# A change to a kernel

A Trainium2 kernel in raw Bass. Each change is traced through the code before it is run; then its result is given, and at the end why.

## The inputs

From the reference program:

~~~python
kernel_name = 'mk_seq_postln_d1_jaxref_r8_310f0e'
~~~

The reference program's inputs, by name, type and shape:

~~~text
L0_attn_x: float32 [16, 512, 128]
L0_attn_Wq: float32 [128, 128]
L0_attn_Wk: float32 [128, 128]
L0_attn_Wv: float32 [128, 128]
L0_attn_Wo: float32 [128, 128]
L0_attn_G1: float32 [128, 8]
L0_attn_G2: float32 [8, 128]
L0_attn_gamma: float32 [128]
L0_attn_beta: float32 [128]
L0_attn_theta: float32 [16, 1, 8]
L0_ffn_router_w: float32 [8, 128]
L0_ffn_rg: float32 [8, 128, 512]
L0_ffn_ru: float32 [8, 128, 512]
L0_ffn_rd: float32 [8, 512, 128]
L0_ffn_sg: float32 [128, 1024]
L0_ffn_su: float32 [128, 1024]
L0_ffn_sd: float32 [1024, 128]
~~~

## The kernel

This version passes the check below. Parts that the changes do not touch are left out, as marked.

~~~python
import concourse.bass as bass
from concourse import mybir
from contextlib import ExitStack
f32 = mybir.dt.float32
f32r = mybir.dt.float32r
bf16 = mybir.dt.bfloat16
i32 = mybir.dt.int32
u32 = mybir.dt.uint32
ALU = mybir.AluOpType
ACT = mybir.ActivationFunctionType
AX = mybir.AxisListType
P = 128
D = 128
B, S = 16, 512
NC = S // P
T = 64
NS = S // T - 1
H, HD = 16, 8
E, FR, FS = 8, 512, 1024
CAP = int(1.25 * B * S / E)
SLOTS = E * CAP
RW = D + 3
NT = B * S
NOWHERE = 4.0 * NT
CT = CAP // P
LATE = 3
NB = 6
DIRECT = 10
# ... lines 29 to 36 left out
def build(nc, x, wqk, wvg, g1t, g2, wo, gamma, beta, theta, rwt, rg, ru, rd, sg, su, sd, out):
# ... lines 38 to 40 left out
    with ctx:
        def sb(name, shape, dt=f32):
            return ctx.enter_context(nc.sbuf_tensor(name, shape, dt))
        def sem(name):
            return ctx.enter_context(nc.semaphore(name))
        xg_d = nc.dram_tensor("dispatched_rows", [SLOTS, RW], f32, kind="Internal").ap()
# ... lines 47 to 49 left out
        ident = sb("ident", [P, P])
        causal = sb("causal", [P, T])
        before = sb("before", [P, P], bf16)
# ... lines 53 to 61 left out
        empty = sb("empty", [P, CT * RW])
# ... lines 63 to 65 left out
        COARSE, FINE = S // 32, 32
        PARTS = 2 * (COARSE + FINE)
# ... lines 68 to 77 left out
        xin = sb("xin", [P, 2, NC, D])
        xb = sb("xb", [P, 2, NC, D])
        xhi = xgT_hi[:, 1, 0:2 * S].rearrange("p (i n) -> p i n", i=2)
        xlo = xgT_lo[:, 1, 0:2 * S].rearrange("p (i n) -> p i n", i=2)
        sq = sb("sq", [P, 2, S])
        QT = sb("QT", [P, 2, 2, 2, 2 * P])
        KT = sb("KT", [P, 2, 2, S])
# ... lines 85 to 87 left out
        VP = sb("VP", [P, 2, NC, 512])
# ... lines 89 to 99 left out
        s1 = sb("s1", [P, NC, D])
        before_f, g1t_s, g2_s = wv[:, 0], s1[0:8, 0], s1[0:8, 1]
        x1 = sb("x1", [P, 2, NC, RW])
        x1T = sb("x1T", [P, S])
# ... lines 104 to 148 left out
        x1t = sb("x1t", [P, 2, NC, D])
# ... lines 150 to 157 left out
        EB2 = ctx.enter_context(nc.psum_tensor("energy_banks", [P, 2, 512], f32))
        EG2 = ctx.enter_context(nc.psum_tensor("energy_and_gate_banks", [P, 2, 512], f32))
        banks = [ctx.enter_context(nc.psum_tensor(f"bank{i}", [P, 512], f32)) for i in range(4)]
        PB, OB, SBK, GB, UB = banks[0:2], EG2[:, 0], banks[2], EG2[:, 1], banks[3]
# ... lines 162 to 165 left out
        pe_xT = sem("x_transposed")
        pe_qk = sem("qk_projected")
        pe_vg = sem("vg_projected")
# ... lines 169 to 173 left out
        pe_x1T = sem("x1_transposed")
# ... lines 175 to 179 left out
        a_x1h = sem("x1hi_ready"); v_x1l = sem("x1lo_ready"); a_sf = sem("shared_silu"); v_h = sem("shared_hidden"); v_xs = sem("shared_added")
        pe_pos = sem("positions")
        a_xhi = sem("xhi_ready"); a_silu = sem("silu_ready"); a_v = sem("v_ready"); a_th = sem("gate_ready")
        a_kt = sem("kt_ready"); a_out = sem("out_copied"); a_x1T = sem("x1T_ready"); a_tw = sem("route_tanh")
        v_xlo = sem("xlo_ready"); v_qk = sem("qk_turned"); v_mask = sem("energies_masked"); v_S = sem("state_masked")
        v_y = sem("gated"); v_bn = sem("stats"); v_ag = sem("moments"); v_ve = sem("variance_eps"); v_ln = sem("ln_steps")
        v_x1 = sem("x1_ready"); v_lg = sem("logits_copied"); v_rt = sem("route_steps"); v_M = sem("choices_ready")
        v_gap = sem("gap_ready"); v_slot = sem("slots_ready"); v_pos = sem("positions_read")
# ... lines 188 to 195 stand in the diff
        e_w = sem("e_weights_split"); s_ld = sem("shared_loaded"); sd_ld = sem("shared_down_loaded_again"); s_w = sem("shared_split")
        e_ix = sem("e_goal_steps"); e_goal = sem("e_goals")
# ... lines 198 to 203 left out
        def need(eng, s, value):
            if value > 0:
                eng.wait_ge(s, value)
        def last(n):
            return min(n, B - 1)
# ... lines 209 to 213 left out
        def shared_turn(b):
            if 2 <= b < DIRECT + 2:
                return b - 2
# ... lines 217 to 222 stand in the diff
            rows = slice(16 * h, 16 * h + 16)
            eng.dma_start(QM[rows, g2, :, :, h % 2].rearrange("p t c n -> p (t c) n"),
                          QT[rows, par, g2].rearrange("p t (c n) -> p (t c) n", c=2)).then_inc(loaded, 16)
        products = KT[:, 0].rearrange("p i (a b) -> p i a b", b=FINE)
        coarse = [sines[:, i, 0:2 * COARSE].rearrange("p (t a) -> p t a", t=2).unsqueeze(3).broadcast_to([P, 2, COARSE, FINE])
                  for i in (0, 1)]
        fine = [sines[:, i, 2 * COARSE:PARTS].rearrange("p (t b) -> p t b", t=2).unsqueeze(2).broadcast_to([P, 2, COARSE, FINE])
# ... lines 230 to 239 left out
        def masks_before_spare(b, k):
            if b == DIRECT + 2:
                return 8 * b + (3, 5)[k]
# ... lines 243 to 248 stand in the diff
            return SBK[:, P:P + 8 * NC]
        def stage2(eng, step):
# ... lines 251 to 257 left out
        SPARE, RELOADED, AGAIN = DIRECT, DIRECT + 1, DIRECT + 2
# ... lines 259 to 269 left out
        def _(sp):
# ... lines 271 to 291 left out
            xg_r = xg_d.rearrange("(e p j) d -> e p j d", e=E, p=P)
            def step(b, par):
# ... lines 294 to 315 left out
                if within(b, -1, 14):
# ... lines 317 to 319 left out
                    for g2 in (0, 1):
                        need(sp, pe_E, 8 * b + 4 * g2 + 4)
                        for h in range(4 if b == -1 else 8):
                            q_by_head(sp, 1 - par, g2, h, g_qm[g2])
                if b == B:
                    sp.wait_ge(pe_av, 4 * B)
                    keep_sum(SPARE, DIRECT)
                    sp.dma_start(sd_s, sd.rearrange("(f p) d -> p f d", p=P)).then_inc(sd_ld, 16)
# ... lines 328 to 334 stand in the diff
                    keep_sum(AGAIN, B - 2)
# ... lines 336 to 348 left out
            def load_x1(n):
                need(sp, m_x1T, n - 2)
                sp.dma_start(x1t[:, 1 - n % 2].rearrange("p c d -> p (c d)"), x1_d[n - 1]).then_inc(m_x1[1 - n % 2], 16)
# ... lines 352 to 376 left out
        def _(gp):
# ... lines 378 to 417 left out
            g.iota(x1[:, 1, :, D], [[1, NC]], base=-S, channel_multiplier=NC,
# ... lines 419 to 422 left out
            g.tensor_tensor(wqk_lo, sq[:, 0], wqk_hi.bitcast(f32), ALU.subtract).then_inc(v_wq, 1)
# ... lines 424 to 432 stand in the diff
            gp.wait_ge(v_qk, 2)
            for g2 in (0, 1):
                for h in range(4, 8):
                    q_by_head(gp, 0, g2, h, g_q0[g2])
            xg_r = xg_d.rearrange("(e p j) d -> e p (j d)", e=E, p=P)
            gp.wait_ge(ld_w, 4 * 16)
            def step(b, par):
                f = b + 1
                def first_rstd(n):
# ... lines 442 to 463 stand in the diff
                    need(gp, pe_S, NS * b + 4)
                    dispatch(b - 1, (1, 2, 3))
                    first_rstd(b)
                    need(gp, pe_S, NS * b + 6)
                    dispatch(b - 1, (4, 5, 6, 7))
# ... lines 469 to 500 left out
                elif b == B - 1:
# ... lines 502 to 507 left out
                    need(gp, pe_S, NS * b + 4)
                    dispatch(b - 1, (4, 5))
                    first_rstd(b)
                    need(gp, pe_av, 4 * b + 2)
                    dispatch(b - 1, (6,))
                    need(gp, pe_S, NS * b + 6)
# ... lines 514 to 519 stand in the diff
                                    ALU.pow).then_inc(g_r2, 1)
                if within(b, -1, 14):
                    need(gp, ld_x, 16 * (f + 1))
                    need(gp, v_ln, 8 * (f - 1))
                    g.tensor_tensor(xb[:, 1 - par], xin[:, 1 - par], bet[:].unsqueeze(1).broadcast_to([P, NC, D]),
                                    ALU.add).then_inc(g_xb, 1)
                if b == 0:
                    gp.wait_ge(s_ld, 48)
                    for i in range(3):
                        hi, lo = (ws_hi[:, i], ws_lo[:, i]) if i < 2 else (flat(sd_hi), flat(sd_lo))
                        g.tensor_copy(hi, sraw[i]).then_inc(s_w, 1)
# ... lines 531 to 537 stand in the diff
            def split(k, kp):
                for i in (0, 1):
# ... lines 540 to 542 left out
                    g.tensor_tensor(we_lo[:, kp, i], wraw[:, kp, i], we_hi[:, kp, i].bitcast(f32),
                                    ALU.subtract).then_inc(e_w, 1)
# ... lines 545 to 547 left out
            def step(e, par):
# ... lines 549 to 552 left out
                for n, (t0, cnt) in enumerate(GROUPS):
                    need(gp, e_y, 3 * e + n + 1)
                    for t in range(t0, t0 + cnt):
                        g.indirect_dma_start(out=sum_d, out_offset=bass.IndirectOffsetOnAxis(ap=goal_i[:, par, t:t + 1], axis=0),
                                             in_=ye[:, par, t, :], in_offset=None, bounds_check=NT - 1,
                                             oob_is_err=False, compute_op=ALU.add).then_inc(e_sc[par], 16)
# ... lines 559 to 569 left out
        def _(act):
# ... lines 571 to 578 left out
            def silu(f, par, i):
                need(act, pe_qk, 4 * f + i + 1)
                need(act, v_qk, 4 * f + i - 1)
                if f == 0 and i == 0:
                    act.wait_ge(v_wq, 1)
                a.activation(sq[:, i % 2], PB[i % 2][:], ACT.Silu).then_inc(a_silu, 1)
# ... lines 585 to 606 left out
            def hidden_hi(b, f, q=None):
                q = shared_turn(b) if q is None else q
                if q is not None:
# ... lines 610 to 613 left out
                    a.activation(hs_hi[:, f], sf[:, n % SF], ACT.Copy).then_inc(a_hh, 1)
            def copy_down(q):
                need(act, pe_dn, q + 1)
                need(act, pe_dT, q)
                a.activation(down_T(q), UB[:], ACT.Copy).then_inc(a_dT, 1)
# ... lines 619 to 628 stand in the diff
                def rows_hi():
                    need(act, a_x1T, b - 1)
                    a.activation(xhi[:, 1], x1T[:], ACT.Copy).then_inc(a_x1h, 1)
                def keys_by_token():
                    for i in (0, 1):
                        need(act, pe_kt, 2 * f + i + 1)
                        need(act, pe_S, NS * (f - 1))
                        a.activation(Kt[:, fp, 2 * i:2 * i + 2], PB[i][:].rearrange("p (c n) -> p c n", c=2),
                                     ACT.Copy).then_inc(a_kt, 1)
                def opening():
                    input_hi()
                    clear(q_space[:, 0:16 * P], 16 * P).then_inc(z_qm, 1)
                    act.wait_ge(v_ang, 1)
                    a.activation(sines[:], sines[:], ACT.Sin).then_inc(c_sin, 1)
                    act.wait_ge(ld_g, 3 * 16)
                    act.wait_ge(c_g, 1)
# ... lines 645 to 660 stand in the diff
                    silu(f, fp, 0)
                    if b == 0:
                        silu(f, fp, 1)
                    copy_out(b, 0, par)
                    if b > 0:
                        silu(f, fp, 1)
# ... lines 667 to 669 left out
                    if b == 0:
                        act.wait_ge(c_pool, 23)
                        a.activation(before[:], before_f, ACT.Copy).then_inc(a_bf, 1)
# ... lines 673 to 760 left out
                def last_block():
                    s0, s1 = spare_turn(b, 0), spare_turn(b, 1)
# ... lines 763 to 782 left out
            def second_choice(b, par):
                need(act, v_gap, b - 1)
                a.activation(x1[:, par, :, D + 2], gapr[:], ACT.Tanh, scale=0.5).then_inc(a_tw, 1)
# ... lines 786 to 789 left out
            def spread_silu(r, f):
                n = 8 * r + f
                need(act, pe_gt, n + 1)
                need(act, v_h, n - 1)
                if r == RELOADED and f == 0:
                    need(act, v_hl, 8 * RELOADED)
                a.activation(sf[:, f % 2], (GB[:], EB2[:, 0])[f % 2], ACT.Silu).then_inc(a_sf, 1)
            copy_down(SPARE)
            copy_out(B - 1, 3, 1)
# ... lines 799 to 819 stand in the diff
                need(act, m_x1T, n)
                a.activation(x1T[:], PB[1][:], ACT.Copy).then_inc(m_a, 1)
                need(act, m_a, n)
                need(act, pe_up, 8 * r)
                a.activation(xhi[:, 1], x1T[:], ACT.Copy).then_inc(a_x1h, 1)
            def step(e, par):
                def split(k, kp, groups):
                    for i in groups:
# ... lines 828 to 831 left out
                        a.activation(xgT_hi[:, kp, P * t0:P * (t0 + n)], PB[(3 * kp + i) % 2][:, 0:P * n],
                                     ACT.Copy).then_inc(e_hi, 1)
# ... lines 834 to 884 left out
        def _(dve):
# ... lines 886 to 888 left out
            def link(ins):
                n_c[0] += 1
                ins.then_inc(c_dve, 1)
                dve.wait_ge(c_dve, n_c[0])
# ... lines 893 to 907 left out
            link(v.tensor_scalar(turns[:], turns[:], MAGIC, None, ALU.subtract))
            for k, part in enumerate(TWO_PI):
                link(v.scalar_tensor_tensor(sines[:], turns[:], -part, angles if k == 0 else sines[:], ALU.mult, ALU.add))
            link(v.scalar_tensor_tensor(sines[:], shift_by[:], 6.283185307179586, sines[:], ALU.mult, ALU.add))
            v.tensor_scalar(sines[:], sines[:], PI_IN, -PI_IN, ALU.min, ALU.max).then_inc(v_ang, 1)
            dve.wait_ge(a_xhi, 1)
# ... lines 914 to 921 stand in the diff
                need(dve, a_silu, 4 * f + i + 1)
                need(dve, pe_av, 4 * (f - 1))
                if i < 2:
                    need(dve, g_qm[1], loads_of_q(f - 2))
                    if f == 2:
                        need(dve, g_q0[1], P // 2)
# ... lines 928 to 930 left out
                v.tensor_tensor(dst, activated, angles, ALU.mult).then_inc(v_qk, 1)
            def mask(b, par, c):
                if within(b, 0, B - 1):
                    need(dve, pe_av, 4 * b + c - 1)
                    for i in (0, 1):
                        need(dve, pe_E, 8 * b + 2 * c + i + 1)
                        v.tensor_tensor(EM[:, c % 2, i].rearrange("p (r h) n -> p r h n", r=2),
                                        (EG2, EB2)[i][:, :, 0:4 * T].rearrange("p r (h n) -> p r h n", h=4),
                                        causal[:].unsqueeze(1).unsqueeze(1).broadcast_to([P, 2, 4, T]), ALU.mult).then_inc(v_mask, 1)
            def mask_state(b, k):
                if within(b, 0, B - 1) and k < NS:
                    need(dve, pe_S, NS * b + k + 1)
                    need(dve, pe_av, 4 * (b - 1) + (k + 1) // 2 + 1)
                    v.tensor_tensor(SM[:, k], SBK[:, 0:128], headmask[:].rearrange("p t n -> p (t n)"),
                                    ALU.mult).then_inc(v_S, 1)
            def shared_add(q, rows, bank=UB):
                if q <= SPARE:
                    need(dve, pe_dT, q + 1)
# ... lines 949 to 954 stand in the diff
                if q is not None:
                    n = 8 * q + f
                    need(dve, a_sf, n + 1)
                    need(dve, pe_up, n + 1)
                    v.tensor_tensor(sf[:, n % SF], sf[:, n % SF], UB[:], ALU.mult).then_inc(v_h, 1)
            def hidden_lo(b, f, q=None):
                q = shared_turn(b) if q is None else q
                if q is not None:
                    n = 8 * q + f
                    need(dve, a_hh, n + 1)
                    v.tensor_tensor(hs_lo[f], sf[:, n % SF], hs_hi[:, f].bitcast(f32), ALU.subtract).then_inc(v_hl, 1)
            def moments(src, dst, n, s_bn, s_ag):
# ... lines 967 to 970 left out
                    v.bn_aggr(dst[:, c], st[:, c]).then_inc(s_ag, 1)
# ... lines 972 to 978 stand in the diff
                                    ALU.subtract, ALU.mult).then_inc(v_x1, 1)
                v.tensor_scalar(x1[:, buf, :, D], x1[:, buf, :, D], 2.0 * S, None, ALU.add).then_inc(v_tok, 1)
            def gate_norm(b):
                need(dve, pe_wo, b)
                need(dve, a_th, 2 * b)
                v.scalar_tensor_tensor(y2[:].rearrange("p c d -> p (c d)"), th[:, (b - 1) % 2], 1.0, PB[0][:], ALU.add,
                                       ALU.mult).then_inc(v_y, 1)
            def gate_moments(b):
                need(dve, v_y, b)
                moments(y2, mv, 2 * (b - 1), v_bn, v_ag)
                v.tensor_scalar(ve[:], mv[:, :, 1], 4 * EPS, None, ALU.add).then_inc(v_ve, 1)
            def centre(b):
                for c in range(NC):
                    v.scalar_tensor_tensor(wv[:, c], y2[:, c], mv[:, c, 0:1], gam[:], ALU.subtract,
                                           ALU.mult).then_inc(v_ln, 1)
            def add_input(b):
                need(dve, v_ln, 8 * (b - 1) + 4)
                need(dve, g_xb, b)
                need(dve, g_r1, b)
                for c in range(NC):
                    v.scalar_tensor_tensor(s1[:, c], wv[:, c], rs[:, c:c + 1], xb[:, (b - 1) % 2, c], ALU.mult,
                                           ALU.add).then_inc(v_ln, 1)
            def second_moments(b):
                need(dve, v_ln, 8 * b)
                moments(s1, mv2, 2 * (b - 1) + 1, v_bn, v_ag)
                v.tensor_scalar(vq[:, 0], mv2[:, :, 1], EPS, None, ALU.add).then_inc(v_M2, 1)
            def mean_square(b):
                need(dve, v_M2, 3 * (b - 1) + 1)
                v.reciprocal(vq[:, 1], vq[:, 0]).then_inc(v_M2, 1)
                need(dve, v_M2, 3 * (b - 1) + 2)
                v.tensor_tensor(vq[:, 1], vq[:, 1], mv2[:, :, 1], ALU.mult).then_inc(v_M2, 1)
                need(dve, v_M2, 3 * (b - 1) + 3)
                v.tensor_scalar(vq[:, 1], vq[:, 1], EPS_RMS, None, ALU.add).then_inc(v_ve, 1)
            def copy_logits(b):
                need(dve, pe_lg, b - 1)
                v.tensor_copy(lg[:].rearrange("p c e -> p (c e)"), PB[1][:, 0:8 * NC]).then_inc(v_lg, 1)
            def two_best(b):
                R = 9 * (b - 2)
                need(dve, v_lg, b - 1)
                for c in range(NC):
                    v.max(m8[:, c], lg[:, c]).then_inc(v_rt, 1)
                need(dve, v_rt, R + 4)
                for c in range(NC):
                    v.max_index(ix8[:, c], m8[:, c], lg[:, c]).then_inc(v_rt, 1)
            def choices(b, par):
                R = 9 * (b - 2)
                v.tensor_tensor(gap[:], m8[:, :, 0], m8[:, :, 1], ALU.subtract).then_inc(v_rt, 1)
                need(dve, v_rt, R + 9)
                v.tensor_tensor(gapr[:], gap[:], rr[:, par, 1], ALU.mult).then_inc(v_gap, 1)
                v.tensor_copy(ixf[:].rearrange("p k c -> p c k"), ix8[:, :, 0:2]).then_inc(v_M, 1)
                need(dve, v_M, 6 * (b - 2) + 1)
                v.tensor_tensor(oh[:], iota8[:], ixf[:].rearrange("p k c -> p (k c)").unsqueeze(2).broadcast_to([P, 2 * NC, 8]),
                                ALU.is_equal).then_inc(v_M, 1)
                need(dve, v_M, 6 * (b - 2) + 2)
                v.tensor_tensor(mb[:], oh[:, 0:NC], oh[:, NC:2 * NC], ALU.add).then_inc(v_M, 1)
            def read_positions(b):
                need(dve, pe_pos, b - 1)
                posb = position_bank(b).rearrange("p (c e) -> p c e", c=NC)
                v.tensor_scalar(over[:], posb, float(CAP), FAR, ALU.is_ge, ALU.mult).then_inc(v_P, 1)
                v.tensor_tensor(slotv[:], posb, eoff[:], ALU.add).then_inc(v_pos, 1)
            def slots(b, par):
                v.tensor_reduce(seen_f[:], mb[:].rearrange("p c e -> p e c"), AX.X, ALU.add).then_inc(v_P, 1)
                need(dve, v_P, 4 * (b - 2) + 2)
                need(dve, v_pos, b + 1)
                v.tensor_tensor(slotv[:], slotv[:], over[:], ALU.add).then_inc(v_P, 1)
                v.tensor_tensor(seen[:], seen[:], seen_f[:], ALU.add).then_inc(v_M, 1)
                need(dve, v_P, 4 * (b - 2) + 3)
                v.tensor_copy(x1[:, par, :, D + 1], ixf[:, 0]).then_inc(v_e0, 1)
                for k in (0, 1):
                    v.tensor_tensor(pick[:, NC * k:NC * (k + 1)], oh[:, NC * k:NC * (k + 1)], slotv[:],
                                    ALU.mult).then_inc(v_M, 1)
                need(dve, v_M, 6 * (b - 2) + 6)
                v.tensor_reduce(slotf[:], pick[:], AX.X, ALU.add).then_inc(v_P, 1)
                need(dve, v_P, 4 * (b - 2) + 4)
                v.tensor_scalar(slot[:, par], slotf[:], float(SLOTS), None, ALU.min).then_inc(v_slot, 1)
            def step(b, par):
# ... lines 1055 to 1079 stand in the diff
                    if back:
                        gate_norm(b)
                    mask_state(b, 2)
                    mask(b, par, 1)
                    mask_state(b, 3)
# ... lines 1085 to 1151 left out
                def with_spare_pairs():
                    s0, s1 = spare_turn(b, 0), spare_turn(b, 1)
                    mask_state(b, 0)
                    if b == DIRECT + 2:
# ... lines 1156 to 1176 left out
                        two_best(b)
                        mask(b, par, 2)
                        mask_state(b, 5)
                        turn(f, fp, 2)
                        turn(f, fp, 3)
# ... lines 1182 to 1196 stand in the diff
                        scale_x1(b - 1, par)
                        mask_state(b, 2)
                        shared_hidden(b, s0, SPARE)
                        turn(f, fp, 0)
                        mask(b, par, 1)
# ... lines 1202 to 1209 left out
                        mask(b, par, 2)
                        mask_state(b, 5)
                        centre(b)
                        add_input(b)
                        two_best(b)
# ... lines 1215 to 1229 stand in the diff
                    shared_hidden(b, s0, SPARE)
                    scale_x1(b - 1, par)
                    mask_state(b, 2)
                    gate_norm(b)
                    shared_hidden(b, s1, SPARE)
# ... lines 1235 to 1256 stand in the diff
                    first_blocks()
                elif b < DIRECT + 2:
# ... lines 1259 to 1264 left out
            def spread_hidden(r, f):
                n = 8 * r + f
                need(dve, a_sf, n + 1)
                need(dve, pe_up, n + 1)
                if f == 0:
                    need(dve, pe_dn, r)
                v.tensor_tensor(hs[:, f], sf[:, f % 2], (UB[:], EB2[:, 1])[f % 2], ALU.mult).then_inc(v_h, 1)
# ... lines 1272 to 1308 stand in the diff
                def goals(k, kp):
                    need(dve, e_ldx, 16 * (k + 1))
                    v.tensor_scalar(second[:], xg[:, kp, :, D + 1], expert[:, 0:1], 2.0, ALU.is_equal,
                                    ALU.mult).then_inc(e_ix, 1)
                    need(dve, e_ix, 4 * k + 1)
                    v.scalar_tensor_tensor(second[:], second[:], 1.0, xg[:, kp, :, D + 2], ALU.subtract,
                                           ALU.mult).then_inc(e_ix, 1)
                    v.tensor_scalar(expert[:], expert[:], 1.0, None, ALU.add).then_inc(e_ix, 1)
                    need(dve, e_ix, 4 * k + 3)
                    v.tensor_scalar(share[:, kp], second[:], 0.5, 0.5, ALU.mult, ALU.add).then_inc(e_ix, 1)
# ... lines 1319 to 1418 left out
        def _(pe):
# ... lines 1420 to 1425 left out
            def project(f, i):
                bank = i % 2
# ... lines 1428 to 1433 stand in the diff
                        pe.wait_ge(a_g, 1)
# ... lines 1435 to 1441 left out
                three(PB[bank][:], wqk_hi[:, cols], wqk_lo[:, cols], xhi[:, 0], xlo[:, 0]).then_inc(pe_qk, 1)
            def down_by_column(q, parts):
                for f in parts:
# ... lines 1445 to 1449 left out
                    ins = t.matmul(UB[:], sd_lo[:, f], hs_hi[:, f], start=False, stop=(f == 7))
                    if f == 7:
                        ins.then_inc(pe_dn, 1)
            def down_back(q, bank):
                need(pe, a_dT, q + 1)
                for c in range(NC):
                    ins = t.transpose(bank[:, P * c:P * (c + 1)], down_T(q)[:, P * c:P * (c + 1)], ident[:])
                ins.then_inc(pe_dT, 1)
            def attend(b, par, c):
# ... lines 1459 to 1468 left out
                for i in range(4):
                    for s in (0, 1):
                        keys = slice(T * s, T * (s + 1))
                        for j in range(4):
                            h = 4 * j + i
                            ins = t.matmul(AV2[32 * j:32 * j + 32, s, cols], VP[keys, par, c, 32 * h:32 * h + 32],
# ... lines 1475 to 1477 left out
            def step(b, par):
# ... lines 1479 to 1533 left out
                def shared_up(f, q=None):
# ... lines 1535 to 1542 left out
                    three(UB[:], ws_hi[:, 1, ff], ws_lo[:, 1, ff], xhi[:, 1], xlo[:, 1]).then_inc(pe_up, 1)
# ... lines 1544 to 1555 left out
                def energies_and_state(c):
# ... lines 1557 to 1567 stand in the diff
                    if f == 0:
                        pe.wait_ge(v_wvg, 1)
                    for c in (0, 1):
                        tok = slice(P * (2 * i + c), P * (2 * i + c + 1))
                        ins = three_r(PB[i][:, 256 * c:256 * c + 256], tok)
                    ins.then_inc(pe_vg, 1)
                def keys_turned():
                    need(pe, v_qk, 4 * f + 4)
                    for i in (0, 1):
                        need(pe, a_v, 4 * f + 2 * i + 2)
                        need(pe, a_th, 2 * f + i + 1)
                        for c in (0, 1):
                            for half in (0, 1):
                                ins = t.transpose(PB[i][:, 256 * c + P * half:256 * c + P * half + P],
                                                  KT[:, fp, half, P * (2 * i + c):P * (2 * i + c + 1)], ident[:])
                        ins.then_inc(pe_kt, 1)
                def opening():
                    input_turned()
                    pe.wait_ge(ld_g, 3 * 16)
                    t.matmul(PB[1][:, 0:D], g1t_s, g2_s, start=True, stop=True).then_inc(c_g, 1)
                    pe.wait_ge(a_wq, 1)
                    pe.wait_ge(v_wq, 1)
                    for i in range(4):
# ... lines 1591 to 1599 stand in the diff
                    if back:
# ... lines 1601 to 1707 left out
                def last_block():
                    s0, s1 = spare_turn(b, 0), spare_turn(b, 1)
# ... lines 1710 to 1716 left out
                    turn_x1(b, par)
# ... lines 1718 to 1720 left out
                    states_and_out(2)
# ... lines 1722 to 1732 stand in the diff
                    first_blocks()
# ... lines 1734 to 1739 left out
            def turn_x1(b, par):
                need(pe, v_x1, 4 * (b - 1))
                need(pe, a_kt, 2 * last(b) + 2)
                need(pe, v_lg, b - 2)
                if b == B:
                    need(pe, v_pos, b)
                for c in range(NC):
                    ins = t.transpose(PB[1][:, P * c:P * (c + 1)], x1[:, par, c, 0:D], ident[:])
                ins.then_inc(pe_x1T, 1)
            def project_out(b):
# ... lines 1750 to 1754 left out
                for c in range(NC):
                    ins = t.matmul(PB[0][:, P * c:P * (c + 1)], oT[:, (b - 1) % 2, P * c:P * (c + 1)], wo_s[:],
                                   start=True, stop=True)
                ins.then_inc(pe_wo, 1)
            def logits(b):
                need(pe, a_x1T, b - 1)
                need(pe, a_silu, 4 * last(b + 1) + 2)
                for c in range(NC):
                    ins = t.matmul(PB[1][:, 8 * c:8 * c + 8], x1T[:, P * c:P * (c + 1)], rwt_s[:], start=True, stop=True)
# ... lines 1764 to 1773 stand in the diff
                mf = mb[:].rearrange("p c e -> p (c e)")
                for k in (1, 2, 3):
                    t.matmul(o[:, 8 * k:8 * NC], ones[:], mf[:, 0:8 * (NC - k)], start=False, stop=False,
                             skip_group_check=True)
                t.matmul(o, before[:], mf, start=False, stop=True).then_inc(pe_pos, 1)
# ... lines 1779 to 1786 left out
            def spread_pair(r, f):
# ... lines 1788 to 1803 left out
            def spread_down(r, cs):
                need(pe, v_h, 8 * r + 7)
                need(pe, sd_ld, 16)
                for c in cs:
                    for f in range(8):
                        if c == 0 and f == 7:
                            need(pe, v_h, 8 * (r + 1))
                        ins = t.matmul(UB[:, P * c:P * (c + 1)], hs[:, f, P * c:P * (c + 1)], sd_s[:, f],
                                       start=(f == 0), stop=(f == 7))
                if NC - 1 in cs:
                    ins.then_inc(pe_dn, 1)
            def turn_again(k, rows):
                need(pe, a_x1h, RELOADED + k)
                need(pe, v_x1l, RELOADED + k)
                for c in range(NC):
                    ins = t.transpose(OB[:, P * c:P * (c + 1)], rows[:, c, 0:D], ident[:])
                ins.then_inc(pe_again, 1)
            attend(B - 1, 1, 3)
# ... lines 1822 to 1844 stand in the diff
                need(pe, m_x1[1 - n % 2], 16 * ((n + 1) // 2 + 1))
                for c in range(NC):
                    ins = t.transpose(PB[1][:, P * c:P * (c + 1)], x1t[:, 1 - n % 2, c], ident[:])
                ins.then_inc(m_x1T, 1)
            def step(e, par):
                def turn_rows(k, kp, groups):
                    need(pe, e_ldx, 16 * (k + 1))
                    for i in groups:
# ... lines 1853 to 1855 left out
                        for c in range(n):
                            ins = t.transpose(PB[bank][:, P * c:P * (c + 1)], xg[:, kp, t0 + c, 0:D], ident[:])
                        ins.then_inc(e_xT, 1)
# ... lines 1859 to 1872 left out
                def down(n):
# ... lines 1874 to 1876 left out
                    for c in range(GROUPS[n][1]):
                        for f in range(4):
                            ins = t.matmul((OB, SBK)[hp][:, P * c:P * (c + 1)], he[:, hp, f, P * c:P * (c + 1)],
# ... lines 1880 to 1949 left out
~~~

## The check

Each version is built for the chip and then run in the instruction-level simulator with its race detector on. The run must end, and the outputs must be finite and agree with the reference within bounds. A version can fail by a data race, a semaphore race, a deadlock, NaN or inf, wrong values, a read of memory that it has not written, or a refusal by the build. The simulator fills memory that was never written with NaN and refuses most reads of bytes that still belong to an earlier tile.

## Change 1, to the kernel above

~~~diff
--- before.py
+++ after.py
@@ -188,8 +188,8 @@
         v_e0 = sem("first_expert_noted"); v_tok = sem("tokens_noted")
         v_M2 = sem("mean_square_steps"); v_P = sem("slot_steps")
         g_xb = sem("x_beta"); g_r1 = sem("rstd1"); g_r2 = sem("rstd2")
-        g_sc = sem("rows_dispatched")
-        g_prod = sem("table_products"); g_q0 = (sem("first_q_by_head_first"), sem("first_q_by_head_second")); g_qm = (sem("q_by_head_first"), sem("q_by_head_second"))
+        g_fill = sem("dispatch_table_filled"); g_sc = (sem("rows_dispatched_even"), sem("rows_dispatched_odd"))
+        g_q0 = (sem("first_q_by_head_first"), sem("first_q_by_head_second")); g_qm = (sem("q_by_head_first"), sem("q_by_head_second"))
         sp_x1 = sem("sums_stored"); xs_free = sem("sums_kept")
         e_ld = sem("expert_weights_loaded"); e_ldx = sem("expert_rows_loaded"); e_xT = sem("e_transposed"); e_gt = sem("e_gate"); e_gu = sem("e_up"); e_dn = sem("e_down")
         e_hi = sem("e_xhi"); e_lo = sem("e_xlo"); e_silu = sem("e_silu"); e_h = sem("e_hidden"); e_y = sem("e_copied")
@@ -217,6 +217,8 @@
             return None
         def spare_turn(b, k):
             return 2 * (b - DIRECT - 2) + k
+        def dispatches(n):
+            return P * (n // 2) if n > 1 else 0
         def loads_of_q(b):
             return P * b + P // 2 if b >= 0 else 0
         def q_by_head(eng, par, g2, h, loaded):
@@ -243,6 +245,8 @@
             return 8 * b + ((-1, 1) if b == B - 1 else (-1, 5))[k]
         def no_ffn(b):
             return DIRECT + 2 <= b < B
+        def input_bank(n):
+            return (UB if n == 1 else PB[0])[:]
         def position_bank(b):
             if no_ffn(b):
                 return (UB[:] if b < B - 1 else PB[1])[:, 0:8 * NC]
@@ -328,7 +332,8 @@
                     load_weights(0, 0)
                 if b == B + 1:
                     keep_sum(RELOADED, DIRECT + 1)
-                    sp.wait_ge(g_sc, P * (B + 1))
+                    for n in (B, B + 1):
+                        sp.wait_ge(g_sc[n % 2], dispatches(n))
                     load_rows(0, 0)
                     sp.wait_ge(e_ldx, 16)
                     load_rows(1, 1)
@@ -424,9 +429,6 @@
             g.memset(empty[:], 0.0).then_inc(c_pool, 1)
             gp.wait_ge(c_pool, 22)
             g.memset(empty[:].rearrange("p (j w) -> p j w", w=RW)[:, :, D:D + 1], NOWHERE).then_inc(c_pool, 1)
-            gp.wait_ge(c_sin, 1)
-            for i in (0, 1):
-                g.tensor_tensor(products[:, i], coarse[1][:, i], fine[0][:, i], ALU.mult).then_inc(g_prod, 1)
             gp.wait_ge(a_wvg, 1)
             g.tensor_tensor(wvg_lo, wvg_s, wvg_hi.bitcast(f32), ALU.subtract).then_inc(v_wvg, 1)
             gp.wait_ge(z_qm, 1)
@@ -442,22 +444,22 @@
                     need(gp, v_ve, 2 * n - 1)
                     g.tensor_tensor(rs[:], ve[:], minus_half[:, 0:NC], ALU.pow).then_inc(g_r1, 1)
                 def dispatch(n, js):
-                    need(gp, g_sc, P * (n - 1))
+                    need(gp, g_fill, P)
                     need(gp, v_slot, n - 1)
                     need(gp, v_e0, n - 1)
                     need(gp, v_tok, n - 1)
                     need(gp, a_tw, n - 1)
                     for j in js:
-                        if n == B - 1 and j == 3:
+                        if n == B - 1 and j == 4:
                             first_rstd(B)
                         g.indirect_dma_start(out=xg_d, out_offset=bass.IndirectOffsetOnAxis(ap=slot[:, n % 2, j:j + 1], axis=0),
                                              in_=x1[:, n % 2, j % NC, :], in_offset=None, bounds_check=SLOTS - 1,
-                                             oob_is_err=False).then_inc(g_sc, 16)
+                                             oob_is_err=False).then_inc(g_sc[n % 2], 16)
                 if b in (1, 2):
                     gp.wait_ge(c_pool, 23)
                     gp.wait_ge(g_qm[1], loads_of_q(b))
                     for e in (range(2) if b == 1 else range(2, E)):
-                        gp.dma_start(xg_r[e], empty[:]).then_inc(g_sc, 16)
+                        gp.dma_start(xg_r[e], empty[:]).then_inc(g_fill, 16)
                 if 3 <= b < DIRECT + 2:
                     need(gp, pe_av, 4 * b + 1)
                     dispatch(b - 1, (0,))
@@ -514,6 +516,8 @@
                     dispatch(b - 1, (7,))
                 elif b > 0 and b < 3:
                     first_rstd(b)
+                if b == B - 1:
+                    dispatch(b, (0,))
                 if within(b, 1, B):
                     need(gp, v_ve, 2 * b)
                     g.tensor_tensor(rr[:, 1 - par], vq[:], minus_half[:].rearrange("p (a c) -> p a c", a=2),
@@ -531,7 +535,7 @@
                         gp.wait_ge(s_w, 2 * i + 1)
                         g.tensor_tensor(lo, sraw[i], hi.bitcast(f32), ALU.subtract).then_inc(s_w, 1)
                 if b >= B - 1:
-                    dispatch(b, range(2 * NC))
+                    dispatch(b, range(b == B - 1, 2 * NC))
             stage1(gp, step, range(-1, B + 2))
             gp.wait_ge(pe_vg, 2 * B)
             gp.wait_ge(pe_dn, SPARE + 1)
@@ -619,10 +623,10 @@
             def step(b, par):
                 f, fp = b + 1, 1 - par
                 front, core = within(b, -1, 14), within(b, 0, B - 1)
-                def input_hi():
-                    need(act, pe_xT, f + 1)
-                    need(act, pe_vg, 2 * f)
-                    a.activation(xhi[:, 0], PB[0][:], ACT.Copy).then_inc(a_xhi, 1)
+                def input_hi(n=f):
+                    need(act, pe_xT, n + 1)
+                    need(act, pe_vg, 2 * n)
+                    a.activation(xhi[:, 0], input_bank(n), ACT.Copy).then_inc(a_xhi, 1)
                 def rows_turned():
                     need(act, pe_x1T, b - 1)
                     a.activation(x1T[:], PB[1][:], ACT.Copy).then_inc(a_x1T, 1)
@@ -645,16 +649,17 @@
                     a.activation(wvg_s[:, D:2 * D], PB[1][:, 0:D], ACT.Copy).then_inc(a_g, 1)
                     act.wait_ge(a_g, 1)
                     a.activation(wvg_hi, wvg_s, ACT.Copy).then_inc(a_wvg, 1)
-                    for i in (0, 1, 2):
+                    for i in range(4):
                         silu(f, fp, i)
                     act.wait_ge(z_vp, 1)
                     values(f, fp, 0)
-                    silu(f, fp, 3)
                     values(f, fp, 1)
+                    input_hi(1)
                     keys_by_token()
                 def first_blocks():
-                    input_hi()
-                    if b == 0:
+                    if b > 0:
+                        input_hi()
+                    else:
                         clear(VP[:, 1].rearrange("p c n -> p (c n)"), 4 * 512).then_inc(z_vp, 1)
                     if b > 0:
                         copy_out(b - 1, 3, 1 - par)
@@ -799,21 +804,21 @@
             act.wait_ge(pe_again, 1)
             act.wait_ge(pe_up, 8 * RELOADED)
             a.activation(xhi[:, 1], OB[:], ACT.Copy).then_inc(a_x1h, 1)
+            for f in range(3):
+                spread_silu(RELOADED, f)
             act.wait_ge(pe_x1T, B - 1)
             a.activation(x1T[:], PB[1][:], ACT.Copy).then_inc(a_x1T, 1)
-            spread_silu(RELOADED, 0)
-            spread_silu(RELOADED, 1)
+            for f in range(3, 6):
+                spread_silu(RELOADED, f)
             second_choice(B, 0)
-            for f in range(2, 6):
-                spread_silu(RELOADED, f)
-            act.wait_ge(pe_x1T, B)
-            a.activation(x1T[:], PB[1][:], ACT.Copy).then_inc(a_x1T, 1)
             spread_silu(RELOADED, 6)
             spread_silu(RELOADED, 7)
-            second_choice(B + 1, 1)
             act.wait_ge(pe_again, 2)
             act.wait_ge(pe_up, 8 * AGAIN)
             a.activation(xhi[:, 1], OB[:], ACT.Copy).then_inc(a_x1h, 1)
+            act.wait_ge(pe_x1T, B)
+            a.activation(x1T[:], PB[1][:], ACT.Copy).then_inc(a_x1T, 1)
+            second_choice(B + 1, 1)
             for f in range(8):
                 spread_silu(AGAIN, f)
             def split_late(r, n):
@@ -914,8 +919,10 @@
             v.tensor_tensor(xlo[:, 0], PB[0][:], xhi[:, 0].bitcast(f32), ALU.subtract).then_inc(v_xlo, 1)
             dve.wait_ge(c_sin, 1)
             by_place = table[:].rearrange("p i (a b) -> p i a b", b=FINE)
+            def table_product(i):
+                link(v.tensor_tensor(by_place[:, i], coarse[0][:, i], fine[1][:, i], ALU.mult))
             def table_sum(i):
-                need(dve, g_prod, i + 1)
+                link(v.tensor_tensor(products[:, i], coarse[1][:, i], fine[0][:, i], ALU.mult))
                 link(v.tensor_tensor(table[:, i], table[:, i], KT[:, 0, i], ALU.add))
             def turn(f, fp, i):
                 dst = QT[:, fp, :, i] if i < 2 else KT[:, fp, i % 2]
@@ -949,6 +956,8 @@
                 else:
                     need(dve, pe_dn, q + 1)
                 need(dve, xs_free, q + 1)
+                if q == 0:
+                    need(dve, g_fill, P)
                 v.tensor_tensor(xs[:, q % 2], rows, bank[:].rearrange("p (c d) -> p c d", c=NC), ALU.add).then_inc(v_xs, 1)
             def shared_hidden(b, f, q=None):
                 q = shared_turn(b) if q is None else q
@@ -972,7 +981,7 @@
                 need(dve, s_ag, 4 * n + 4)
             def scale_x1(b, buf):
                 need(dve, g_r2, b)
-                need(dve, g_sc, P * (b - 1))
+                need(dve, g_sc[(b - 1) % 2], dispatches(b - 1))
                 need(dve, sp_x1b, rows_stored(b - 1))
                 for c in range(NC):
                     v.tensor_scalar(x1[:, buf, c, 0:D], s1[:, c], mv2[:, c, 0:1], rr[:, buf, 0, c:c + 1],
@@ -1055,25 +1064,27 @@
                 f, fp = b + 1, 1 - par
                 front = within(b, -1, 14)
                 back, route = within(b, 1, B), within(b, 2, B + 1)
-                def input_lo():
-                    need(dve, a_xhi, f + 1)
-                    need(dve, pe_vg, 2 * f)
-                    v.tensor_tensor(xlo[:, 0], PB[0][:], xhi[:, 0].bitcast(f32), ALU.subtract).then_inc(v_xlo, 1)
+                def input_lo(n=f):
+                    need(dve, a_xhi, n + 1)
+                    need(dve, pe_vg, 2 * n)
+                    v.tensor_tensor(xlo[:, 0], input_bank(n), xhi[:, 0].bitcast(f32), ALU.subtract).then_inc(v_xlo, 1)
                 def rows_of_block_lo():
                     need(dve, a_x1h, b - 1)
                     v.tensor_tensor(xlo[:, 1], x1T[:], xhi[:, 1].bitcast(f32), ALU.subtract).then_inc(v_x1l, 1)
                 def opening():
-                    for i in (0, 1):
-                        link(v.tensor_tensor(by_place[:, i], coarse[0][:, i], fine[1][:, i], ALU.mult))
+                    table_product(0)
                     table_sum(0)
+                    table_product(1)
                     turn(f, fp, 0)
                     table_sum(1)
                     turn(f, fp, 1)
                     turn(f, fp, 2)
                     turn(f, fp, 3)
+                    input_lo(1)
                 def first_blocks():
                     mask_state(b, 0)
-                    input_lo()
+                    if b > 0:
+                        input_lo()
                     mask(b, par, 0)
                     mask_state(b, 1)
                     turn(f, fp, 0)
@@ -1182,15 +1193,16 @@
                         hidden_lo(b, s0, SPARE)
                         choices(b, par)
                         centre(b)
+                        shared_hidden(b, s1, SPARE)
                         add_input(b)
                         mask_state(b, 6)
-                        shared_hidden(b, s1, SPARE)
                         mask(b, par, 3)
                         read_positions(b)
                         second_moments(b)
                         mean_square(b)
                     else:
                         input_lo()
+                        slots(b - 1, 1 - par)
                         mask(b, par, 0)
                         mask_state(b, 1)
                         hidden_lo(b - 1, spare_turn(b - 1, 1), SPARE)
@@ -1215,15 +1227,15 @@
                         choices(b, par)
                         turn(f, fp, 3)
                         mask_state(b, 6)
-                        second_moments(b)
-                        mean_square(b)
                         shared_hidden(b, s1, SPARE)
                         mask(b, par, 3)
                         read_positions(b)
-                    slots(b, par)
+                        second_moments(b)
+                        mean_square(b)
                 def last_block():
                     s0, s1 = spare_turn(b, 0), spare_turn(b, 1)
                     mask_state(b, 0)
+                    slots(b - 1, 1 - par)
                     mask(b, par, 0)
                     mask_state(b, 1)
                     hidden_lo(b - 1, spare_turn(b - 1, 1), SPARE)
@@ -1235,22 +1247,21 @@
                     mask(b, par, 1)
                     mask_state(b, 3)
                     gate_moments(b)
+                    copy_logits(b)
                     hidden_lo(b, s0, SPARE)
-                    copy_logits(b)
                     mask_state(b, 4)
+                    two_best(b)
+                    choices(b, par)
+                    mask(b, par, 2)
+                    mask_state(b, 5)
                     centre(b)
                     add_input(b)
-                    mask(b, par, 2)
-                    mask_state(b, 5)
                     hidden_lo(b, s1, SPARE)
-                    two_best(b)
-                    choices(b, par)
                     mask_state(b, 6)
+                    read_positions(b)
                     mask(b, par, 3)
+                    slots(b, par)
                     second_moments(b)
-                    mean_square(b)
-                    read_positions(b)
-                    slots(b, par)
                 if b == -1:
                     opening()
                 elif b < 2:
@@ -1272,37 +1283,38 @@
             def rows_lo(r):
                 need(dve, a_x1h, r + 1)
                 v.tensor_tensor(xlo[:, 1], OB[:], xhi[:, 1].bitcast(f32), ALU.subtract).then_inc(v_x1l, 1)
+            rows_lo(RELOADED)
+            mean_square(B - 1)
+            gate_norm(B)
+            spread_hidden(RELOADED, 0)
+            gate_moments(B)
             scale_x1(B - 1, 0)
-            rows_lo(RELOADED)
-            gate_norm(B)
-            gate_moments(B)
-            spread_hidden(RELOADED, 0)
+            spread_hidden(RELOADED, 1)
+            centre(B)
+            spread_hidden(RELOADED, 2)
             copy_logits(B)
             two_best(B)
+            add_input(B)
+            spread_hidden(RELOADED, 3)
             choices(B, 0)
-            spread_hidden(RELOADED, 1)
-            centre(B)
-            add_input(B)
+            spread_hidden(RELOADED, 4)
             second_moments(B)
+            spread_hidden(RELOADED, 5)
             mean_square(B)
+            read_positions(B)
+            spread_hidden(RELOADED, 6)
+            slots(B, 0)
+            spread_hidden(RELOADED, 7)
+            scale_x1(B, 1)
             dve.wait_ge(m_x1[0], 16)
             shared_add(SPARE, x1t[:, 0], PB[0])
-            spread_hidden(RELOADED, 2)
-            read_positions(B)
-            slots(B, 0)
-            spread_hidden(RELOADED, 3)
-            spread_hidden(RELOADED, 4)
-            scale_x1(B, 1)
-            spread_hidden(RELOADED, 5)
-            spread_hidden(RELOADED, 6)
-            spread_hidden(RELOADED, 7)
+            rows_lo(AGAIN)
             copy_logits(B + 1)
             two_best(B + 1)
+            shared_add(RELOADED, x1t[:, 1])
             choices(B + 1, 1)
             read_positions(B + 1)
             slots(B + 1, 1)
-            rows_lo(AGAIN)
-            shared_add(RELOADED, x1t[:, 1])
             for f in range(8):
                 spread_hidden(AGAIN, f)
             def step(e, par):
@@ -1428,6 +1440,8 @@
                 if i == 0:
                     need(pe, a_xhi, f + 1)
                     need(pe, v_xlo, f + 1)
+                    if f == 1:
+                        need(pe, a_kt, 1)
                 elif i == 1:
                     need(pe, a_x1T, f - 2)
                     if f == 0:
@@ -1557,11 +1571,12 @@
                     if core:
                         energies(c)
                         state(c, 1)
-                def input_turned():
-                    need(pe, ld_x, 16 * (f + 1))
-                    need(pe, a_kt, 2 * f - 1)
+                def input_turned(n=f):
+                    need(pe, ld_x, 16 * (n + 1))
+                    if n > 1:
+                        need(pe, a_kt, 2 * n - 1)
                     for c in range(NC):
-                        ins = t.transpose(PB[0][:, P * c:P * (c + 1)], xin[:, fp, c], ident[:])
+                        ins = t.transpose(input_bank(n)[:, P * c:P * (c + 1)], xin[:, n % 2, c], ident[:])
                     ins.then_inc(pe_xT, 1)
                 def values_projected(i):
                     need(pe, a_silu, 4 * f + 3 + i)
@@ -1591,9 +1606,11 @@
                         project(f, i)
                     values_projected(0)
                     values_projected(1)
+                    input_turned(1)
                     keys_turned()
                 def first_blocks():
-                    input_turned()
+                    if b > 0:
+                        input_turned()
                     states_and_out(0)
                     project(f, 0)
                     energies_and_state(0)
@@ -1722,11 +1739,11 @@
                     down_by_column(SPARE, (2, 3))
                     energies_and_state(2)
                     down_by_column(SPARE, (4,))
+                    positions(b)
                     states_and_out(3)
                     down_by_column(SPARE, (5,))
                     energies_and_state(3)
                     down_by_column(SPARE, (6, 7))
-                    positions(b)
                 if b == -1:
                     opening()
                 elif b < 2:
@@ -1764,10 +1781,11 @@
                 ins.then_inc(pe_lg, 1)
             def positions(b):
                 need(pe, v_M, 6 * (b - 2) + 3)
-                need(pe, v_S, NS * (last(b) + 1))
                 if no_ffn(b):
                     need(pe, v_h, 8 * SPARE + spare_turn(b, 1) + 1)
                     need(pe, v_lg, b - 1)
+                else:
+                    need(pe, v_S, NS * (last(b) + 1))
                 o = position_bank(b)
                 t.matmul(o.rearrange("p (c e) -> p c e", c=NC), ones[:], seen[:].unsqueeze(1).broadcast_to([P, NC, 8]),
                          start=True, stop=False)
@@ -1822,23 +1840,26 @@
             pe.wait_ge(m_x1[1], 16)
             turn_again(0, x1t[:, 1])
             project_out(B)
+            for f in range(3):
+                spread_pair(RELOADED, f)
             turn_x1(B, 0)
-            spread_pair(RELOADED, 0)
+            spread_pair(RELOADED, 3)
             logits(B)
-            spread_pair(RELOADED, 1)
+            spread_pair(RELOADED, 4)
+            spread_pair(RELOADED, 5)
             positions(B)
             down_back(SPARE, PB[0])
-            for f in range(2, 6):
-                spread_pair(RELOADED, f)
-            turn_x1(B + 1, 1)
             spread_pair(RELOADED, 6)
             spread_pair(RELOADED, 7)
+            turn_again(1, x1[:, 0])
+            spread_down(RELOADED, (0, 1))
+            turn_x1(B + 1, 1)
+            spread_down(RELOADED, (2,))
             logits(B + 1)
-            spread_down(RELOADED, (0, 1))
+            spread_down(RELOADED, (3,))
+            spread_pair(AGAIN, 0)
             positions(B + 1)
-            turn_again(1, x1[:, 0])
-            spread_down(RELOADED, (2, 3))
-            for f in range(8):
+            for f in range(1, 8):
                 spread_pair(AGAIN, f)
             spread_down(AGAIN, (0, 1))
             def turn_late(n):
~~~

### Trace

1. The diff, in order.
 - `g_sc` becomes a pair by parity, `g_fill` is new, `g_prod` goes.
 - `dispatches(n)` and `input_bank(n)` (UB for block 1, else PB[0]) are new.
 - SP waits on both `g_sc`.
 - Pool loses the `products` multiplies and its `c_sin` wait; `dispatch` waits on `g_fill` instead of the previous dispatch; one row of block 15 is dispatched earlier.
 - ACT and PE handle input 1 in `opening`; the silu order changes.
 - DVE computes `products`, waits on `g_fill` in `shared_add(0)`, defers `slots`, and reorders `last_block` and the tail.
 - PE drops the `v_S` wait for no-ffn positions, moves `positions(15)` up, and reorders the tail.

2. Counts of the split semaphore. The fill is 2 DMAs at b=1 and 6 at b=2: 8*16 = 128 = P on `g_fill`, and every wait asks for the full P. A dispatch is 8*16 = 128. `dispatches(2)` = 128 on even, `dispatches(3)` = 128 on odd, `dispatches(15)` = 896 for n=3,5..15 (7 blocks), and `dispatches(16)` = `dispatches(17)` = 1024. All agree. `range(b == B - 1, 2 * NC)` is 1..7 at 15 and 0..7 at 16, so block 15 also totals 8.

3. Can dispatch n+2 meet a wait meant for n? Dispatch(n+2) needs `v_slot` n+1, which comes from `slots(n+2)`. On DVE that follows `scale_x1(n+1)`, which waits `g_sc[n%2] >= dispatches(n)`. In the tail, `slots(16)` follows `scale_x1(15)`, and `slots(17)` follows `scale_x1(16)`. So increments of one parity are ordered around their waits.

4. Can x1 or slot be rewritten under a running DMA? `scale_x1(m)` fills buffer (m+1)%2, last read by dispatch(m-1), and waits for exactly that. ACT's `second_choice` needs `v_gap`, later on DVE. `slots(b-1)` in step b writes the slot buffer of dispatch(b-3), already awaited by `scale_x1(b-2)` one step earlier. Consecutive dispatches may overlap on `xg_d`, but their slots are distinct, and the eight DMAs of one dispatch already overlapped. The fill precedes all of them through `g_fill`.

5. The fill's source `empty`: the old `scale_x1(2)` wait of P covered it, and `dispatches(1)` is 0. If `xs` lies over `empty` (its declaration is left out), `need(dve, g_fill, P)` at q=0 replaces that order.

6. Opening, UB. PE transposes x(1) into UB from `xin[:, 1]` after `ld_x` 32. ACT copies after `pe_xT` 2 and `pe_vg` 2, so block 0 has finished with xhi; DVE waits `a_xhi` 2 and `pe_vg` 2. `project(1,0)` waits `a_xhi` 2, `v_xlo` 2 and the new `a_kt` 1, which replaces the guard on PB[0]. Input 2 keeps `a_kt` 3. The next UB use printed is shared work from b=2, behind these. SP's x load lies in omitted lines; nothing printed makes it depend on `keys_turned`.

7. Does silu 3 before `values(0)` block? It needs `pe_qk` 4 and `v_qk` 2; the four projections precede the values on PE, and `values_projected(0)` wants `a_silu` 3. No cycle.

8. Tables on DVE. `products[:, i]` is KT[:, 0, i]; `link` waits out each product before the sum. `turn(2)` and `turn(3)` overwrite KT[:, 0] only after both sums. `turn(0)` preceded `table_sum(1)` before as well. Operands are SBUF, the same shape [P,16,32], and DVE has waited on `c_sin`.

9. Deferred slots. Step 12 no longer does its own, 13 does 12, 14 does 13, and 15 does 14 and then 15. Each comes before the `choices` that rewrites oh, mb and ixf. `v_P` stays 4 per block with `read_positions` first. `v_M` is 3 from choices plus 3 from slots, so `positions(b)` at 6(b-2)+3 sees `seen` complete. The following write of `seen` waits `v_pos` b+1, after `pe_pos`.

10. `last_block`. PE waits at `positions(15)` for `v_M` 81, `v_h` 88 and `v_lg` 14. DVE reaches `choices(15)` after `mask_state(15,4)`, which needs state 4 from `states_and_out(2)`, ahead of positions on PE. `mask(2)` and `mask_state(5)` need `energies_and_state(2)`, also ahead. `mask_state(6)` needs `states_and_out(3)`, after positions, and DVE meets it after choices. The dropped `v_S` guarded SBK, but positions 12..14 lie in UB and 15 in PB[1], guarded by `v_h` and `v_lg`. Steps 0 and 1 have no positions, so states must carry their own SBK waits.

11. Pool at 15: dispatch(15,(0,)) waits for `slots(15)`, whose predecessor `add_input(15)` needs `g_r1` 15, already issued by Pool. Then `g_r2` waits `v_ve` 30 from `mean_square(15)`, which follows only `rows_lo(RELOADED)`; that chain runs through PE, ACT and SP. `scale_x1(15)` afterwards gets `g_r2` 15. `first_rstd(16)` at j==4 waits `v_ve` 31 from `gate_moments(16)`, before `scale_x1(15)` on DVE. No cycle.

12. Tail, first round. PE pairs 0..2 need hidden 0; `turn_x1(16)` needs `v_x1` 60, issued after hidden 0. ACT does silu 0..2, then the x1T copy. DVE does hidden 1, centre, hidden 2, then `copy_logits(16)`, which needs logits after pair 3. Choices(16) follows hidden 3; PE pairs 4 and 5 need hidden 2 and 3 at most, then positions. Hidden 4 and 5 have their pairs before positions. `down_back` rewrites PB[0]; `gate_norm(16)` read it before `v_x1` 60, for which PE waited.

13. Tail, second round. `turn_again(1)` needs `v_x1l` 12, so OB was read. `spread_down` begins at `v_h` 8r+7, so hidden 6 has read UB. `turn_x1(17)` needs `v_x1` 64 and `v_lg` 15. ACT copies x1T after `pe_x1T` 16, and logits(16) is earlier on PE, where the Trainium skill says matmuls complete in program order. `shared_add(RELOADED)` needs `pe_dn` 12, given by `spread_down((3,))` before `spread_pair(AGAIN, 0)`; that pair's wait on `v_xs` is in omitted lines, but the earlier order put the same pair after the same UB read. Choices(17) then releases positions(17). SBK was read by `read_positions(16)` long before.

14. Statistics: `mean_square(15)` still precedes `gate_moments(16)`, so `v_ve` runs 30, 31, 32. s1 and mv2 are rewritten only after `scale_x1(15)`; `vq` is rewritten after `g_r2` 15.

15. Forecast: no failure follows from the printed lines. The riskiest new access is the overlap of dispatches on x1 and slot, closed by `need(dve, g_sc[(b - 1) % 2], dispatches(b - 1))`. Residual risk lies in the omitted SP and `spread_pair` waits. The version should pass.

Verdict before the run: it passes the check (chance of passing: 77 in 100).

### Result

The version passed the check.

## Why change 1 passed

A near version failed with a data race:

~~~text
RaceCondition: Single-core race (core 0)
WRITE(empty) without proper synchronization with prior op READ(empty) that updates dispatch_table_filled to 128, but this WRITE only waited on dispatch_table_filled >= 0. The prior op is SDMA packets on SWDGE queue 0 (qPoolDynamic) engines 0,1,2,3,4,5,6,7,8,9,10,11,12,13,14,15 (#15 on engine 0).
Prior Instruction I-724 :  PL DMACopy out=[dt.float32@dispatched_rows_set+1173760:[[1310, 128], [1, 1310]]] in=[dt.float32@empty_set:[[1310, 128], [1, 1310]]] queue=qPoolDynamic mode=Copy oob_is_err=True cce_op=AluOpType.bypass single_packet=False ant_dge_precooked=False  update:S[dispatch_table_filled]+=16
[cut]
~~~

From that version to this one:

~~~diff
--- before.py
+++ after.py
@@ -957,4 +957,6 @@
                     need(dve, pe_dn, q + 1)
                 need(dve, xs_free, q + 1)
+                if q == 0:
+                    need(dve, g_fill, P)
                 v.tensor_tensor(xs[:, q % 2], rows, bank[:].rearrange("p (c d) -> p c d", c=NC), ALU.add).then_inc(v_xs, 1)
             def shared_hidden(b, f, q=None):
~~~

The easiest place to break was the lifetime of `empty`, source of the eight fill DMAs. Before the change those DMAs counted on the single `g_sc`, and DVE's `need(dve, g_sc, P * (b - 1))` in `scale_x1(2)` asked for 128, the whole fill, so later DVE work was also ordered behind the fill's reads.

The change counts the fill on `g_fill` and has `scale_x1` wait for `dispatches(b - 1)`. For `scale_x1(2)` that is `dispatches(1)` = 0, so DVE lost that order. The two lines `if q == 0:` and `need(dve, g_fill, P)` in `shared_add` restore it before the first write of `xs`.

The near version lacks exactly those lines. Its message reports a WRITE to `empty` against a fill DMA's READ that brings `dispatch_table_filled` to 128, with only a wait for 0. The writing instruction is cut off; likely it is the `xs` write, with `xs` laid over `empty` in a declaration left out.

The rule comes from the message: an engine's write must be ordered behind the completion of the DMA that still reads those bytes, here by a wait on its semaphore. The DMA page of the Trainium skill agrees that the full increment is the ordering an author has. Several of the other new orders rest on printed waits such as `need(dve, g_sc[(b - 1) % 2], dispatches(b - 1))`; others rest partly on lines left out.

On a chip. No chip run of this version is shown, and a pass in the simulator leaves that open.

The trace in hindsight. The forecast was right. Step 5 decided it: it saw that the old `scale_x1(2)` wait of 128 covered the fill, that `dispatches(1)` is 0, and that the new `g_fill` wait replaces that order if `xs` lies over `empty`. The near version's message supports that overlap. Step 15 nevertheless ranked the overlap of dispatches on `x1` and `slot` as riskiest.

Step 1 has a slip of wording: `dispatch(b, (0,))` sends not one row but one indirect DMA of 128 rows, one per partition. Recounted: fill 128, `dispatches(15)` 896, `dispatches(16)` and `dispatches(17)` 1024, `v_M` 81, `v_h` 88, `v_x1` 60 and 64.

Steps 6, 10, 12 and 13 rested partly on left-out lines: SP's x load, the state waits on SBK, `spread_pair`. The pass settles those for the simulator's check.

To carry over. When one semaphore is split so that a DMA counts on a new one, list every engine the old wait ordered and check that each later writer of the DMA's source bytes, under any overlaid name, is still ordered behind that DMA's completion, as by its own wait on the new semaphore or through an engine that waited on it.
